# Adjacency list builder: 16-bit copy of the sorted destinations for the row gather, and shorter row and start arithmetic

A Trainium2 kernel in raw Bass, reviewed for correctness before it was run.

## The reference

~~~python
import numpy as np
import jax
import jax.numpy as jnp
def _softmax(x, axis=-1):
    return jax.nn.softmax(x, axis=axis)
def _gelu(x):
    return jax.nn.gelu(x, approximate=True)
def _silu(x):
    return jax.nn.silu(x)
def _sigmoid(x):
    return jax.nn.sigmoid(x)
def _layernorm(x, axis=-1, eps=1e-05):
    m = jnp.mean(x, axis=axis, keepdims=True)
    v = jnp.var(x, axis=axis, keepdims=True)
    return (x - m) / jnp.sqrt(v + eps)
def _scatter_add(tgt, idx, src, axis=0):
    return tgt.at[idx].add(src)
def _segment_sum(src, seg, n):
    return jax.ops.segment_sum(src, seg, n)
kernel_name = 'mk_gnn_resnorm_d2_gnn_r16_bc76da'
def setup_inputs(seed: int=0):
    np.random.seed(seed)
    _w = jnp.asarray
    def _rec_inputs():
        import jax
        import jax.numpy as jnp
        _gk = jax.random.key(seed)
        x = -0.0003713 + 1 * jax.random.normal(jax.random.fold_in(_gk, 1), (6250, 128), jnp.float32)
        _s = jax.random.randint(jax.random.fold_in(_gk, 2), (100000,), 0, 6250, jnp.int32)
        _d = jax.random.randint(jax.random.fold_in(_gk, 3), (100000,), 0, 6250, jnp.int32)
        _loop = jnp.arange(6250, dtype=jnp.int32)
        src = jnp.concatenate([_s, _d, _loop])
        dst = jnp.concatenate([_d, _s, _loop])
        _o = jnp.argsort(dst, stable=True)
        src = src[_o]
        dst = dst[_o]
        edge_attr_16 = 0.000254156 + 0.999948 * jax.random.normal(jax.random.fold_in(_gk, 11), (206250, 16), jnp.float32)
        edge_attr_16_n2 = 0.000254156 + 0.999948 * jax.random.normal(jax.random.fold_in(_gk, 12), (206250, 16), jnp.float32)
        return (x, src, dst, edge_attr_16, edge_attr_16_n2)
    x, src, dst, edge_attr_16, edge_attr_16_n2 = _rec_inputs()
    def _L0_gnn_setup():
        import jax, jax.numpy as jnp
        import numpy as np
        N_NODES = 6250
        N_EDGES = 100000
        D = 128
        K = 5
        ALPHA = 0.1
        key = jax.random.key(seed)
        k1, k2, k3 = jax.random.split(key, 3)
        x = jax.random.normal(k1, (N_NODES, D), dtype=jnp.float32)
        edge_index = jax.random.randint(k2, (2, N_EDGES), 0, N_NODES, dtype=jnp.int64)
        weight = jax.random.normal(k3, (D, D), dtype=jnp.float32) * (1.0 / np.sqrt(D))
        bias = jnp.zeros((D,), dtype=jnp.float32)
        return {'x': x, 'edge_index': edge_index, 'weight': weight, 'bias': bias}
    _L0_gnn_all = _L0_gnn_setup()
    _L0_gnn_in = {k: v for k, v in _L0_gnn_all.items() if k in ('weight', 'bias')}
    del _L0_gnn_all
    def _L1_gnn_setup():
        import jax, jax.numpy as jnp
        import numpy as np
        N = 3125
        E = 50000
        D_IN = 128
        SH = 16
        EA = 16
        H = 8
        DQ = 64
        DK = 64
        DV = 128
        HID = 64
        def _conv_per_edge(x_src, edge_attr, edge_sh, Wang, Wlin, W1, b1, W2):
            rad = jax.nn.relu(edge_attr @ W1 + b1) @ W2
            g = edge_sh @ Wang.T
            return x_src * g @ Wlin * rad
        key = jax.random.key(seed)
        ks = jax.random.split(key, 20)
        g = lambda k, shape, fan: jax.random.normal(k, shape, jnp.float32) / np.sqrt(fan)
        return {'node_attr': jax.random.normal(ks[0], (N, D_IN), jnp.float32), 'edge_attr': jax.random.normal(ks[1], (E, EA), jnp.float32), 'edge_sh': jax.random.normal(ks[2], (E, SH), jnp.float32), 'Wq': g(ks[3], (D_IN, DQ), D_IN), 'Wang_k': g(ks[4], (D_IN, SH), SH), 'Wlin_k': g(ks[5], (D_IN, DK), D_IN), 'W1k': g(ks[6], (EA, HID), EA), 'b1k': jnp.zeros((HID,), jnp.float32), 'W2k': g(ks[7], (HID, DK), HID), 'Wang_v': g(ks[8], (D_IN, SH), SH), 'Wlin_v': g(ks[9], (D_IN, DV), D_IN), 'W1v': g(ks[10], (EA, HID), EA), 'b1v': jnp.zeros((HID,), jnp.float32), 'W2v': g(ks[11], (HID, DV), HID), 'Wdot': g(ks[12], (DQ // H, DK // H), DQ // H), 'Wout': g(ks[13], (DV, DV), DV), 'edge_index': jax.random.randint(ks[14], (2, E), 0, N, jnp.int64)}
    _L1_gnn_all = _L1_gnn_setup()
    _L1_gnn_in = {k: v for k, v in _L1_gnn_all.items() if k in ('Wq', 'Wang_k', 'Wlin_k', 'W1k', 'b1k', 'W2k', 'Wang_v', 'Wlin_v', 'W1v', 'b1v', 'W2v', 'Wdot', 'Wout')}
    del _L1_gnn_all
    return {'x': x, 'src': src, 'dst': dst, 'edge_attr_16': edge_attr_16, 'edge_attr_16_n2': edge_attr_16_n2, 'L0_gnn_weight': _L0_gnn_in['weight'], 'L0_gnn_bias': _L0_gnn_in['bias'], 'L1_gnn_Wq': _L1_gnn_in['Wq'], 'L1_gnn_Wang_k': _L1_gnn_in['Wang_k'], 'L1_gnn_Wlin_k': _L1_gnn_in['Wlin_k'], 'L1_gnn_W1k': _L1_gnn_in['W1k'], 'L1_gnn_b1k': _L1_gnn_in['b1k'], 'L1_gnn_W2k': _L1_gnn_in['W2k'], 'L1_gnn_Wang_v': _L1_gnn_in['Wang_v'], 'L1_gnn_Wlin_v': _L1_gnn_in['Wlin_v'], 'L1_gnn_W1v': _L1_gnn_in['W1v'], 'L1_gnn_b1v': _L1_gnn_in['b1v'], 'L1_gnn_W2v': _L1_gnn_in['W2v'], 'L1_gnn_Wdot': _L1_gnn_in['Wdot'], 'L1_gnn_Wout': _L1_gnn_in['Wout']}
def reference(x, src, dst, edge_attr_16, edge_attr_16_n2, L0_gnn_weight, L0_gnn_bias, L1_gnn_Wq, L1_gnn_Wang_k, L1_gnn_Wlin_k, L1_gnn_W1k, L1_gnn_b1k, L1_gnn_W2k, L1_gnn_Wang_v, L1_gnn_Wlin_v, L1_gnn_W1v, L1_gnn_b1v, L1_gnn_W2v, L1_gnn_Wdot, L1_gnn_Wout):
    import jax
    import jax.numpy as jnp
    def _L0_gnn_ref(x, edge_index, weight, bias):
        import jax, jax.numpy as jnp
        import numpy as np
        N_NODES = 6250
        N_EDGES = 100000
        D = 128
        K = 5
        ALPHA = 0.1
        N = x.shape[0]
        loops = jnp.tile(jnp.arange(N, dtype=edge_index.dtype)[None, :], (2, 1))
        ei = jnp.concatenate([edge_index, loops], axis=1)
        ew = jnp.ones((ei.shape[1],), dtype=x.dtype)
        row, col = (ei[0], ei[1])
        deg = jax.ops.segment_sum(ew, col, num_segments=N)
        dinv = jnp.where(deg > 0, jax.lax.rsqrt(deg), 0.0).astype(x.dtype)
        w = dinv[row] * ew * dinv[col]
        def spmm(h):
            return jax.ops.segment_sum(h[col] * w[:, None], row, num_segments=N)
        x_out = x * ALPHA
        h = x
        coef = (1.0 - ALPHA) / K
        for _ in range(K):
            h = spmm(h)
            x_out = x_out + coef * h
        return x_out @ weight.T + bias
    def _L1_gnn_ref(node_attr, edge_attr, edge_sh, Wq, Wang_k, Wlin_k, W1k, b1k, W2k, Wang_v, Wlin_v, W1v, b1v, W2v, Wdot, Wout, edge_index):
        import jax, jax.numpy as jnp
        import numpy as np
        N = 3125
        E = 50000
        D_IN = 128
        SH = 16
        EA = 16
        H = 8
        DQ = 64
        DK = 64
        DV = 128
        HID = 64
        def _conv_per_edge(x_src, edge_attr, edge_sh, Wang, Wlin, W1, b1, W2):
            rad = jax.nn.relu(edge_attr @ W1 + b1) @ W2
            g = edge_sh @ Wang.T
            return x_src * g @ Wlin * rad
        src, dst = (edge_index[0], edge_index[1])
        n = node_attr.shape[0]
        e = src.shape[0]
        q = (node_attr @ Wq).reshape(n, H, DQ // H)
        x_src = node_attr[src]
        k = _conv_per_edge(x_src, edge_attr, edge_sh, Wang_k, Wlin_k, W1k, b1k, W2k).reshape(e, H, DK // H)
        v = _conv_per_edge(x_src, edge_attr, edge_sh, Wang_v, Wlin_v, W1v, b1v, W2v).reshape(e, H, DV // H)
        alpha = jnp.einsum('ehq,qk,ehk->eh', q[dst], Wdot, k)
        amax = jax.ops.segment_max(alpha, dst, num_segments=n)
        ealpha = jnp.exp(alpha - amax[dst])
        denom = jax.ops.segment_sum(ealpha, dst, num_segments=n)
        attn = ealpha / denom[dst]
        out = jax.ops.segment_sum(attn[..., None] * v, dst, num_segments=n)
        return out.reshape(n, DV) @ Wout
    edge_index = jnp.stack([src, dst])
    x = _layernorm(x + _L0_gnn_ref(x, edge_index, L0_gnn_weight, L0_gnn_bias), axis=-1)
    x = _layernorm(x + _L1_gnn_ref(x, edge_attr_16, edge_attr_16_n2, L1_gnn_Wq, L1_gnn_Wang_k, L1_gnn_Wlin_k, L1_gnn_W1k, L1_gnn_b1k, L1_gnn_W2k, L1_gnn_Wang_v, L1_gnn_Wlin_v, L1_gnn_W1v, L1_gnn_b1v, L1_gnn_W2v, L1_gnn_Wdot, L1_gnn_Wout, edge_index), axis=-1)
    return x
_drawn_inputs = setup_inputs
def setup_inputs(seed=0):
    import zlib
    import numpy as np
    out = dict(_drawn_inputs(seed))
    spreads = {'L0_gnn_bias': (0.0, 0.1), 'L1_gnn_b1k': (0.0, 0.1), 'L1_gnn_b1v': (0.0, 0.1)}
    factors = {}
    for name, (base, spread) in spreads.items():
        noise = np.random.default_rng([zlib.crc32(name.encode()), seed]).standard_normal(out[name].shape)
        drawn = base * np.exp(spread * noise) if base else spread * noise
        out[name] = jnp.asarray(drawn.astype(out[name].dtype))
    for name, factor in factors.items():
        out[name] = (out[name] * factor).astype(out[name].dtype)
    return out
~~~

## The kernel before

This version passed the check below.

Parts that the change does not touch are left out, as marked.

~~~python
from contextlib import ExitStack
import numpy as np
import concourse.bass as bass
from concourse import mybir
F32 = mybir.dt.float32
BF16 = mybir.dt.bfloat16
F16 = mybir.dt.float16
I32 = mybir.dt.int32
F8 = mybir.dt.float8e4
FR = mybir.dt.float32r
U8 = mybir.dt.uint8
U16 = mybir.dt.uint16
ALU = mybir.AluOpType
ACT = mybir.ActivationFunctionType
AX = mybir.AxisListType
P = 128
D = 128
DQ = 64
H = 8
EA = 16
HID = 64
GT = 4
GE = GT * P
HOPS = 5
ALPHA = 0.1
EPS = 1e-5
BIG = 2.0 ** 100
ROW = D + 2 * H
EXACT = 63
SLOTS = 64
HI = 32
WT = 8
WE = WT * P
PER = 16
MARK = 2.0 ** -11
BIT_16 = 88
BIT_SIXTEENTH = 24
SPAN = 64
EARLY_PAIRS = 2
LOW = 4
# ... lines 41 to 44 left out
def semaphores(nc, ctx):
    held = {}
    def sem(name):
        if name not in held:
            held[name] = ctx.enter_context(nc.semaphore(name))
        return held[name]
    return sem
def clear_spent(eng, spent):
    nums = sorted(spent)
    while nums:
# ... lines 55 to 58 left out
        del nums[0:n]
    spent.clear()
def first(k):
    return isinstance(k, int) and k == 0
# ... lines 63 to 69 left out
def program(nc, a, out):
    N = a["n_nodes"]
    NB = a["x"].shape[0] // P
    NP = NB * P
    TILES = a["src_cols"].shape[1]
    G = TILES // GT
    TRASH = NP * NB
    halves = [(0, NB // 2), (NB // 2, NB)]
    T_bytes = nc.dram_tensor("adjacency_bytes", [NP, P * SPAN], U8, kind="Internal").ap()
    T_full = nc.dram_tensor("adjacency_full", [(TRASH + WE) * P, 1], F32, kind="Internal").ap()
    parts = {kind: nc.dram_tensor(f"parts_{kind}", [2 * EA, G * GE], F32, kind="Internal").ap()
             for kind in ("sh", "ea")}
    x1_table = nc.dram_tensor("x1_table", [NP, D], F32, kind="Internal").ap()
    q_first = nc.dram_tensor("q_first", [G * GE + -(-NP // GE) * GE, DQ], F32, kind="Internal").ap()
    q_table = nc.dram_tensor("q_table", [NP, DQ], F32, kind="Internal").ap()
    by_place = {name: nc.dram_tensor(f"{name}_in_order", [NP], F32, kind="Internal").ap() for name in ("dinv", "q_place")}
    in_order = {name: nc.dram_tensor(f"{name}_in_order", [NP, D], F32, kind="Internal").ap() for name in ("feats",)}
    neg_table = nc.dram_tensor("neg_table", [a["chain_dst"].shape[1] // 2, 2 * P], F32, kind="Internal").ap()
    keep_table = nc.dram_tensor("keep_table", [a["chain_dst"].shape[1] // 2, 2 * P], F32, kind="Internal").ap()
    same_row = nc.dram_tensor("same_row", [1, G * GE], F32, kind="Internal").ap()
    sums_table = nc.dram_tensor("sums_table", [G * GE, ROW], F32, kind="Internal").ap()
    next_table = nc.dram_tensor("next_table", [a["tile_dst"].shape[1], ROW], F32, kind="Internal").ap()
    def as_matrix(t):
        return t[0:NP * NP, :].rearrange("(d s) o -> d (s o)", s=NP)
    def by_block(t):
        return t.rearrange("(b p) d -> p b d", p=P)
    with ExitStack() as whole:
        def keep(name, shape, dt=F32):
            return whole.enter_context(nc.sbuf_tensor(name, shape, dt))
# ... lines 99 to 109 left out
        fpos = keep("fpos", [P, a["tile_dst"].shape[1]])
        crowded = keep("crowded", [P, 1], I32)
        spent = []
        sem = semaphores(nc, whole)
        with ExitStack() as lists:
            def listed(name, shape, dt=F32):
                return lists.enter_context(nc.sbuf_tensor("lists_" + name, shape, dt))
            coarse = listed("coarse", [P, G], I32)
            node = listed("node", [P, NB])
            node_half = listed("node_half", [P, NB])
            row_cells = 2 * -(-NB // 2)
            rows_by = [listed("below_row", [P, row_cells]), listed("row_raw", [P, row_cells]), listed("row", [P, row_cells]),
                       listed("row_i", [P, row_cells], I32)]
            find_crowded(nc, a, crowded, spent, coarse, node, node_half, rows_by, NB, G)
            build_by_lists(nc, sem, a, T_bytes, crowded, 0, same_row, ident, dinv, first_edge, last_edge, has_edges, coarse, node,
                           node_half, rows_by, NB, NP, G)
        build_adjacency(nc, sem, a, T_full, F32, parts, crowded, 1, q_first, same_row, ident, dinv, first_edge,
                        last_edge, has_edges, NB, NP, G, TRASH)
        locate_edges(nc, a, spent, ident, dinv, first_edge, last_edge, has_edges, by_place, dinv_s, src_s, fpos, q_place,
                     row_first, row_next, neg_table, keep_table, NB, G)
        with nc.sbuf_tensor("feats_hops", [P, NB, D], F32) as feats:
            propagate(nc, sem, a, T_bytes, crowded, 0, parts, q_first, ident, dinv_s, x_res, feats, by_block, NB, G)
            propagate_full(nc, sem, a, as_matrix(T_full), crowded, 1, in_order["feats"], ident, dinv, x_res, feats, by_block, NB, halves)
            first_layer(nc, a, sem, spent, NB, ident, x_res, feats, dinv_s, x1_table, q_first, q_place, q_table, G)
        edge_attention(nc, a, sem, spent, parts, x1_table, src_s, q_first, same_row, neg_table, keep_table, sums_table, ident,
                       fpos, G)
        last_layer(nc, a, sem, spent, sums_table, next_table, x1_table, ident, row_first, row_next, has_edges, x_res, out, NB, N, G)
def find_crowded(nc, a, crowded, spent, coarse, node, node_half, rows_by, NB, G):
    TILES = a["dst"].shape[1] // P
    with ExitStack() as ctx:
        def sb(name, shape, dt=F32):
            return ctx.enter_context(nc.sbuf_tensor("c_" + name, shape, dt))
        dst = sb("dst", [P, TILES], I32)
        later = sb("later", [P, TILES], I32)
        same = sb("same", [P, TILES])
        node_i = sb("node_i", [P, NB], I32)
        signs = [sb(f"signs{n}", [P, G], BF16) for n in range(2)]
        below_row, row_raw, row, row_i = rows_by
        most = sb("most", [P, 1])
        ones = sb("ones", [P, P])
        over = ctx.enter_context(nc.psum_tensor("c_over", [P, 512], F32))
        loaded = ctx.enter_context(nc.semaphore("c_loaded"))
        compared = ctx.enter_context(nc.semaphore("c_compared"))
        joined = ctx.enter_context(nc.semaphore("c_joined"))
        coarse_in = ctx.enter_context(nc.semaphore("c_coarse_in"))
        numbered = ctx.enter_context(nc.semaphore("c_numbered"))
        signed = ctx.enter_context(nc.semaphore("c_signed"))
        found = ctx.enter_context(nc.semaphore("c_found"))
        spent.extend(held.num for held in (loaded, compared, joined, coarse_in, numbered, signed, found))
        block = ctx.enter_context(nc.Block())
        @block.sync
        def _(sp):
            sp.dma_start(dst[:], a["dst"].rearrange("o (p t) -> (o p) t", p=P)).then_inc(loaded, 16)
            sp.dma_start(coarse[:], a["dst_coarse"].to_broadcast([P, G])).then_inc(coarse_in, 16)
            sp.dma_start(later[:], a["dst_later"].rearrange("o (p t) -> (o p) t", p=P)).then_inc(loaded, 16)
        @block.gpsimd
        def _(pool):
            nc.gpsimd.iota(node_i[:], [[P, NB]], base=0, channel_multiplier=1).then_inc(numbered, 1)
        @block.scalar
        def _(act):
            act.wait_ge(compared, 1)
            nc.scalar.activation(signs[1][:, 0:1], ones[:, 0:1], ACT.Sign).then_inc(signed, 1)
            act.wait_ge(coarse_in, 16)
            act.wait_ge(numbered, 3)
            for b in range(2 * EARLY_PAIRS):
                act.wait_ge(signed, b)
                nc.scalar.activation(signs[b % 2][:], coarse[:], ACT.Sign, bias=node_half[:, b:b + 1], scale=-1.0,
                                     accum_out=below_row[:, b:b + 1]).then_inc(signed, 1)
        @block.tensor
        def _(pe):
            pe.wait_ge(compared, 3)
            nc.tensor.matmul(over[:, 0:1], ones[:], most[:], start=True, stop=True).then_inc(joined, 1)
        @block.vector
        def _(dve):
            nc.vector.memset(ones[:], 1.0).then_inc(compared, 1)
            dve.wait_ge(numbered, 1)
            nc.vector.tensor_copy(node[:], node_i[:]).then_inc(numbered, 1)
            dve.wait_ge(numbered, 2)
            nc.vector.tensor_scalar(node_half[:], node[:], -0.5, None, ALU.add).then_inc(numbered, 1)
            dve.wait_ge(loaded, 32)
            nc.vector.tensor_tensor(same[:], dst[:], later[:], ALU.is_equal).then_inc(compared, 1)
            dve.wait_ge(compared, 2)
            nc.vector.tensor_reduce(most[:], same[:], AX.X, ALU.max).then_inc(compared, 1)
            dve.wait_ge(joined, 1)
            nc.vector.tensor_scalar(crowded[:], over[:, 0:1], 0.5, None, ALU.is_gt).then_inc(compared, 1)
            at = slice(0, 2 * EARLY_PAIRS)
            dve.wait_ge(signed, 1 + 2 * EARLY_PAIRS)
            nc.vector.tensor_scalar(row_raw[:, at], below_row[:, at], 0.5, G / 2 - 1.0, ALU.mult, ALU.add).then_inc(found, 1)
            dve.wait_ge(found, 1)
            nc.vector.tensor_scalar(row[:, at], row_raw[:, at], 0.0, None, ALU.max).then_inc(found, 1)
            nc.vector.tensor_scalar(row_i[:, at], row_raw[:, at], 0.0, None, ALU.max).then_inc(found, 1)
            dve.wait_ge(found, 3)
            dve.wait_ge(compared, 4)
def build_by_lists(nc, sem, a, T, flag, value, same_row, ident, dinv, first_edge, last_edge, has_edges, coarse, node,
                   node_half, rows_by, NB, NP, G):
    LW = -(-NB // 2)
    LO = LOW * LW
    HW = HI // 4
    M = -(-NB // 2)
    BATCH = 32
    NBATCH = P // BATCH
    TILE = 16
    STAGE = 64
    LATE = 8192
# ... lines 214 to 220 left out
    with ExitStack() as ctx:
        def sb(name, shape, kind=F32):
            return ctx.enter_context(nc.sbuf_tensor("lists_" + name, shape, kind))
# ... lines 224 to 229 left out
        iota_hi = sb("iota_hi", [P, HW], I32)
        one_byte = sb("one_byte", [P, 2], I32)
        signs = [sb(f"signs{n}", [P, GE], BF16) for n in range(2)]
        below_row, row_raw, row, row_i = rows_by
        below = sb("below", [P, 2 * M])
        inside = sb("inside", [P, 2 * M])
        start = sb("start", [P, 2 * M])
        start_i = sb("start_i", [P, 2 * M], I32)
        count = sb("count", [P, NB])
        rows = [sb(f"rows{s}", [P, 2, GE], I32) for s in range(2)]
        runs = [sb(f"runs{s}", [P, 2, SLOTS, 2], I32) for s in range(2)]
        valid = [sb(f"valid{s}", [P, 2, SLOTS]) for s in range(2)]
        code = [sb(f"code{s}", [P, 2, SLOTS]) for s in range(2)]
# ... lines 243 to 258 left out
        rows_ps = [ctx.enter_context(nc.psum_tensor(f"lists_rows_ps{r}", [P, 2, 512], F32)) for r in range(2)]
        turn_ps = [ctx.enter_context(nc.psum_tensor(f"lists_turn_ps{s}", [P, 512], F32)) for s in range(2)]
        table_ps = [ctx.enter_context(nc.psum_tensor(f"lists_table_ps{s}", [P, 4, P], I32)) for s in range(2)]
# ... lines 262 to 291 left out
        def _(sp):
            def body():
                sp.dma_start(dst_p[:], a["dst"].rearrange("o (p t) -> (o p) t", p=P)).then_inc(cols_in, 16)
                sp.dma_start(old_p[:], a["dst_before"].rearrange("o (p t) -> (o p) t", p=P)).then_inc(cols_in, 16)
                sp.wait_ge(same_set, 1)
# ... lines 297 to 311 left out
        def _(act):
            def body():
                n_signed = [0]
                def sign(src, n, into, b):
                    if n_signed[0] >= 2:
                        act.wait_ge(signed, n_signed[0] - 1)
                    nc.scalar.activation(signs[n_signed[0] % 2][:, 0:n], src, ACT.Sign, bias=node_half[:, b:b + 1],
                                         scale=-1.0, accum_out=into[:, b:b + 1]).then_inc(signed, 1)
                    n_signed[0] += 1
                def count_rows(m):
                    for b in of_pair[m]:
                        sign(coarse[:], G, below_row, b)
                def count_inside(m, par):
                    sign(rows[m % 2][:, par, :], GE, below, of_pair[m][par])
                def evict(t):
# ... lines 327 to 335 left out
                    if at == 0 and g < 3:
                        act.wait_ge(pads_clear, g + 1)
                    spans = staged[g % 3][:, at * half:(at + 1) * half, :].rearrange("q n c -> q (n c)").bitcast(U16)
                    spans = spans.rearrange("q (s r w) -> q s r w", s=2, w=SPAN // 2)
                    nc.scalar.copy(spans[:, :, :, 0:LW],
# ... lines 341 to 356 left out
        def _(pool):
            def body():
                def fetch_rows(m):
                    if m >= EARLY_PAIRS:
                        pool.wait_ge(row_ready, m + 1 - EARLY_PAIRS)
                    for par, b in enumerate(of_pair[m]):
                        nc.gpsimd.indirect_dma_start(
                            rows[m % 2][:, par, :], None, a["dst"].rearrange("o (g e) -> (o g) e", e=GE),
                            bass.IndirectOffsetOnAxis(ap=row_i[:, b:b + 1], axis=0)).then_inc(rows_got[m % 2], 16)
                def fetch_runs(m):
                    pool.wait_ge(start_ready, m + 1)
                    if m >= 2:
                        pool.wait_ge(coded, m - 1)
                    for par, b in enumerate(of_pair[m]):
                        nc.gpsimd.indirect_dma_start(
                            runs[m % 2][:, par, :, :].rearrange("p e two -> p (e two)"), None, a["pairs"],
                            bass.IndirectOffsetOnAxis(ap=start_i[:, b:b + 1], axis=0)).then_inc(runs_got[m % 2], 16)
                fetch_rows(0)
                nc.gpsimd.memset(ones[:], 1.0).then_inc(pool_step, 1)
# ... lines 376 to 410 left out
        def _(dve):
            def body():
# ... lines 413 to 417 left out
                def find_row(m):
                    at = slice(2 * m, 2 * m + len(of_pair[m]))
                    dve.wait_ge(signed, signed_rows[m])
                    chain(nc.vector.tensor_scalar(row_raw[:, at], below_row[:, at], 0.5, G / 2 - 1.0, ALU.mult, ALU.add))
                    chain(nc.vector.tensor_scalar(row[:, at], row_raw[:, at], 0.0, None, ALU.max))
                    nc.vector.tensor_scalar(row_i[:, at], row_raw[:, at], 0.0, None, ALU.max).then_inc(row_ready, 1)
                def find_start(m):
                    at = slice(2 * m, 2 * m + len(of_pair[m]))
                    dve.wait_ge(signed, signed_inside[m])
                    chain(nc.vector.tensor_scalar(inside[:, at], below[:, at], 0.5, GE / 2.0, ALU.mult, ALU.add))
                    chain(nc.vector.scalar_tensor_tensor(out=start[:, at], in0=row[:, at], scalar=float(GE),
                                                         in1=inside[:, at], op0=ALU.mult, op1=ALU.add))
                    nc.vector.tensor_copy(start_i[:, at], start[:, at]).then_inc(start_ready, 1)
                def list_runs(m):
                    s = m % 2
                    dve.wait_ge(runs_got[s], gathered(m))
                    for par, b in enumerate(of_pair[m]):
                        ins = nc.vector.tensor_scalar(valid[s][:, par, :], runs[s][:, par, :, 1], node[:, b:b + 1], 0.0,
                                                      ALU.is_equal, ALU.add, accum_out=count[:, b:b + 1])
                        ins.then_inc(dve_prep, 1)
# ... lines 438 to 442 left out
                    if m >= 2:
                        dve.wait_ge(turned, m - 1)
                    chain(nc.vector.scalar_tensor_tensor(out=code[s][:], in0=valid[s][:], scalar=-float(LATE),
                                                         in1=runs[s][:, :, :, 0], op0=ALU.mult, op1=ALU.add))
                    n = len(of_pair[m])
                    nc.vector.tensor_copy(code[s][:, 0:n, SLOTS - 1],
                                          self_code[:, 2 * m:2 * m + n]).then_inc(coded, 1)
                def decode(m):
                    s = m % 2
                    dve.wait_ge(turned, m + 1)
                    if m >= 2:
                        dve.wait_ge(hot, NBATCH * (m - 1))
                        dve.wait_ge(hot_by_pool, NBATCH * (m - 1))
                    chain(nc.vector.tensor_scalar(ci[s][:], turn_ps[s][:, 0:P], float(LATE), None, ALU.add))
                    nc.vector.tensor_scalar(word_lo[s], ci[s][:], 8, None, ALU.logical_shift_right)
                    nc.vector.tensor_scalar(odd_lo[s][:], ci[s][:], P, 1, ALU.bitwise_and, ALU.logical_shift_right)
# ... lines 459 to 492 left out
                def clear_pads(s):
                    nc.vector.memset(staged[s][:].rearrange("q n c -> q (n c)").bitcast(I32), 0).then_inc(pads_clear, 1)
                chain(nc.vector.tensor_scalar(self_code[:], node[:], -float(LATE), None, ALU.add))
                chain(nc.vector.memset(one_byte[:], 0))
                for half in range(2):
# ... lines 498 to 517 left out
                    if 0 <= m + 1 < M:
                        decode(m + 1)
                chain(nc.vector.tensor_scalar(deg[:], count[:], 1.0, None, ALU.add))
                nc.vector.tensor_copy(aside[:], aside_i[:]).then_inc(fin, 1)
                chain(nc.vector.tensor_scalar(has_edges[:], count[:], 1.0, None, ALU.is_ge))
                dve.wait_ge(fin, 1)
                chain(nc.vector.tensor_tensor(shift[:], start[:, 0:NB], aside[:], ALU.subtract))
                chain(nc.vector.tensor_tensor(shift[:], shift[:], has_edges[:], ALU.mult))
                chain(nc.vector.tensor_tensor(first_edge[:], shift[:], aside[:], ALU.add))
                chain(nc.vector.scalar_tensor_tensor(out=final[:], in0=start[:, 0:NB], scalar=-1.0, in1=count[:],
                                                     op0=ALU.add, op1=ALU.add))
                chain(nc.vector.tensor_scalar(last_edge[:], final[:], 0.0, None, ALU.max))
                dve.wait_ge(rooted, 1)
                chain(nc.vector.reciprocal(dinv[:], root[:]))
# ... lines 532 to 569 left out
def build_adjacency(nc, sem, a, T_flat, dt, parts, flag, value, q_first, same_row, ident, dinv, first_edge, last_edge,
                    has_edges, NB, NP, G, TRASH):
    TILES = G * GT
    NW = TILES // WT
    NBITS = (NP - 1).bit_length()
    BITS = 2 * NBITS
    MARKED = 9
    EDGE = EA * G * GE // P
    CUT = EDGE // (NW // 2)
    T = T_flat[0:NP * NP, :].rearrange("(d s) o -> d (s o)", s=NP)
    tag = "half_" if dt == F16 else "full_"
    with ExitStack() as ctx:
        def sb(name, shape, kind=F32):
            return ctx.enter_context(nc.sbuf_tensor(tag + name, shape, kind))
# ... lines 584 to 636 left out
        equal = [[ctx.enter_context(nc.psum_tensor(tag + f"equal{r}_{c}", [P, 512], F32)) for c in range(2)]
                 for r in range(2)]
        deg_ps = ctx.enter_context(nc.psum_tensor(tag + "deg_ps", [P, 512], F32))
        pre_ps = ctx.enter_context(nc.psum_tensor(tag + "pre_ps", [P, 512], F32))
        col_ps = ctx.enter_context(nc.psum_tensor(tag + "col_ps", [P, 512], F32))
# ... lines 642 to 671 left out
        def _(sp):
            def body():
# ... lines 674 to 676 left out
                sp.dma_start(dst_i[:], a["dst_cols"]).then_inc(cols_in, 16)
                sp.dma_start(dst_p[:], a["dst"].rearrange("o (p t) -> (o p) t", p=P)).then_inc(cols_in, 16)
                sp.dma_start(old_p[:], a["dst_before"].rearrange("o (p t) -> (o p) t", p=P)).then_inc(cols_in, 16)
                sp.wait_ge(same_set, 1)
# ... lines 681 to 684 left out
                def both_keys(edges, s):
                    sp.dma_start(keys[s][0:NBITS, :],
                                 a["src"][:, edges].to_broadcast([NBITS, WE])).then_inc(row_in[s], 16)
                    sp.dma_start(keys[s][NBITS:BITS, :],
                                 a["dst"][:, edges].to_broadcast([NBITS, WE])).then_inc(row_in[s], 16)
                def load_keys(k, s):
                    w = k * 2 + s
# ... lines 692 to 705 left out
        def _(act):
            def body():
                act.wait_ge(zeros_set, 2)
                for b in range(NB):
                    act.dma_start(T[b * P:(b + 1) * P, :], zeros[:, 0:NP]).then_inc(cleared, 16)
                tail = WE // P
                for t in range(tail):
# ... lines 713 to 724 left out
                halve(0)
                def stored(kind, row):
                    rows = parts[kind][row * EA:(row + 1) * EA, :]
                    return rows.rearrange("f e -> (f e)").rearrange("(p c) -> p c", p=P)
                STORES = [[(n, kind, part_n)] for part_n in range(2) for n, kind in enumerate(("sh", "ea"))]
# ... lines 730 to 933 left out
def propagate(nc, sem, a, T, flag, value, parts, q_first, ident, dinv, x_res, feats, by_block, NB, G):
    RING = 4
    WIDE_RING = 3
    AHEAD = WIDE_RING - 1
    SHARE = 32
    STEPS = 2 * NB
    TOTAL = HOPS * STEPS
    GROUPS = P // 2
    COLS = GROUPS * NB
    CHUNK = COLS // 7
# ... lines 944 to 948 left out
    NQ = len(quads)
    EARLY = COLS // P // 4
    ZERO = PER * P
    SPLITS = G * GE // ZERO
    CUT = EA * G * GE // P // SPLITS
    EVERY = 4
    assert EVERY * SPLITS + RING + 8 <= TOTAL
    with ExitStack() as ctx:
        def sb(name, shape, dt=F32):
            return ctx.enter_context(nc.sbuf_tensor(name, shape, dt))
        ring = [sb(f"t_ring{r}", [P, GROUPS, SPAN], U8) for r in range(RING)]
        wide = [sb(f"t_wide{r}", [P, COLS], FR) for r in range(WIDE_RING)]
        U = [sb(f"scaled{p}", [P, NB, D], FR) for p in range(2)]
        HT = sb("summed_t", [D, NB * P])
        W = [sb(f"rescaled{s}", [P, 4, D]) for s in range(2)]
# ... lines 964 to 968 left out
        acc = [ctx.enter_context(nc.psum_tensor(f"acc{c}", [P, 512], F32)) for c in range(7)]
        turned = ctx.enter_context(nc.psum_tensor("turned", [P, 512], F32))
# ... lines 971 to 1238 left out
def propagate_full(nc, sem, a, T, flag, value, in_order, ident, dinv, x_res, feats, by_block, NB, halves):
    STEPS = 2 * NB
    RING = max(r for r in range(1, 8) if STEPS % r == 0)
    TURNS = STEPS // RING
    WIDE = max(b1 - b0 for b0, b1 in halves) * P
# ... lines 1244 to 1247 left out
    NQ = len(quads)
    with ExitStack() as ctx:
        def sb(name, shape, dt=F32):
            return ctx.enter_context(nc.sbuf_tensor("full_" + name, shape, dt))
        ring = [sb(f"t_ring{r}", [P, WIDE]) for r in range(RING)]
        U = sb("scaled", [P, NB, D])
        HT = sb("summed_t", [D, NB * P])
        S1 = [sb(f"with_loop{s}", [P, 4, D]) for s in range(2)]
        dinv2 = sb("dinv2", [P, NB])
        acc = [ctx.enter_context(nc.psum_tensor(f"full_acc{c}", [P, 512], F32)) for c in range(7)]
        spare = ctx.enter_context(nc.psum_tensor("full_spare", [P, 512], F32))
# ... lines 1259 to 1299 left out
        def _(pe):
            def body():
                def hop(k):
# ... lines 1303 to 1320 left out
                    for q, (b, n) in enumerate(quads):
                        if q >= 2 or not first(k):
                            pe.wait_ge(looped, k * NQ + max(q - 1, 0))
                        for j in range(n):
                            tr = nc.tensor.transpose(turned[q % 2][:, j * P:(j + 1) * P],
# ... lines 1326 to 1360 left out
        def _(dve):
            def body():
# ... lines 1363 to 1367 left out
                def hop(k):
# ... lines 1369 to 1374 left out
                    for q, (b, n) in enumerate(quads):
# ... lines 1376 to 1378 left out
                        if q >= 2 or not first(k):
                            dve.wait_ge(s1_added, k * NQ + max(q - 1, 0))
                        nc.vector.tensor_tensor(S1[q % 2][:, 0:n, :],
                                                turned[q % 2][:, 0:n * P].rearrange("p (b d) -> p b d", d=D),
# ... lines 1383 to 1400 left out
def first_layer(nc, a, whole_sem, spent, NB, ident, x_res, feats, dinv, x1_table, q_out, q_place, q_table, G):
    Q = [(b, min(4, NB - b)) for b in range(0, NB, 4)]
    NQ = len(Q)
    with ExitStack() as ctx:
        def sb(name, shape, dt=F32):
            return ctx.enter_context(nc.sbuf_tensor(f"l0_{name}", shape, dt))
        def pair(name, shape):
            return [sb(f"{name}{s}", shape) for s in range(2)]
        def ps(name):
            return ctx.enter_context(nc.psum_tensor(f"l0_{name}", [P, 512], F32))
        def sem(name):
            held = ctx.enter_context(nc.semaphore(f"l0_{name}"))
# ... lines 1413 to 1456 left out
        def _(sp):
# ... lines 1458 to 1461 left out
            for h in range(H):
                e = DQ // H
                sp.dma_start(wdot[h * e:(h + 1) * e, h * e:(h + 1) * e], a["Wdot"]).then_inc(w_in, 16)
            sp.dma_start(mid_dst[:], a["dst"][:, middle:middle + 1].to_broadcast([P, 1])).then_inc(mid_in, 16)
            for q, (b, n) in enumerate(Q):
                sp.wait_ge(normalised, q + 1)
# ... lines 1468 to 1477 left out
        def _(pool):
# ... lines 1479 to 1488 left out
            nc.gpsimd.indirect_dma_start(
                mid_q[:], None, q_table,
                bass.IndirectOffsetOnAxis(ap=mid_ix[:, 0:1], axis=0)).then_inc(mid_got, 16)
        @block.tensor
        def _(pe):
# ... lines 1494 to 1618 left out
def locate_edges(nc, a, spent, ident, dinv, first_edge, last_edge, has_edges, by_place, dinv_s, src_s, fpos, q_place, row_first,
                 row_next, neg_table, keep_table, NB, G):
    N = G // 2
    C = a["chain_dst"].shape[1]
    B = a["tile_dst"].shape[1] // P
    with ExitStack() as ctx:
        def sb(name, shape, dt=F32):
            return ctx.enter_context(nc.sbuf_tensor(f"s_{name}", shape, dt))
# ... lines 1627 to 1643 left out
        turned = [ctx.enter_context(nc.psum_tensor(f"s_turned{c}", [P, 512], F32)) for c in range(4)]
        order_ps = [ctx.enter_context(nc.psum_tensor(f"s_order_ps{n}", [P, 512], F32)) for n in range(2)]
        src_in = ctx.enter_context(nc.semaphore("s_src_in"))
        place_set = ctx.enter_context(nc.semaphore("s_place_set"))
        out_done = [ctx.enter_context(nc.semaphore(f"s_out_done{n}")) for n in range(2)]
        back_in = [ctx.enter_context(nc.semaphore(f"s_back_in{n}")) for n in range(2)]
        ordered_done = ctx.enter_context(nc.semaphore("s_ordered_done"))
        src_set = ctx.enter_context(nc.semaphore("s_src_set"))
        tiles_in = ctx.enter_context(nc.semaphore("s_tiles_in"))
        chain_in = ctx.enter_context(nc.semaphore("s_chain_in"))
        counted = ctx.enter_context(nc.semaphore("s_counted"))
        steps = ctx.enter_context(nc.semaphore("s_steps"))
        small = ctx.enter_context(nc.semaphore("s_small"))
        kept = ctx.enter_context(nc.semaphore("s_kept"))
        stored = ctx.enter_context(nc.semaphore("s_stored"))
        scanned = ctx.enter_context(nc.semaphore("s_scanned"))
        turn_done = ctx.enter_context(nc.semaphore("s_turn_done"))
        copied = ctx.enter_context(nc.semaphore("s_copied"))
# ... lines 1662 to 1764 left out
def edge_attention(nc, a, whole_sem, spent, parts, x1_table, src_ix, q_first, same_row, neg_table, keep_table, sums_table, ident,
                   fpos, G):
    N = G // 2
    BATCH = 4
    before = list(spent)
    spent.clear()
    NBATCH = -(-N // BATCH)
    LAG = 7
    VR = 8
    XR = 3
    K = 2 * GT
    with ExitStack() as ctx:
        def sb(name, shape, dt=F32):
            return ctx.enter_context(nc.sbuf_tensor(f"e_{name}", shape, dt))
        def pair(name, shape, dt=F32):
            return [sb(f"{name}{s}", shape, dt) for s in range(2)]
        def sem(name):
            held = ctx.enter_context(nc.semaphore(f"e_{name}"))
# ... lines 1783 to 1827 left out
        turn_ps = ctx.enter_context(nc.psum_tensor("e_turn_ps", [P, 2, GE], F32))
        ring_ps = [ctx.enter_context(nc.psum_tensor(f"e_ring_ps{s}", [P, 2, GE], F32)) for s in range(2)]
        q_ps = ctx.enter_context(nc.psum_tensor("e_q_ps", [P, GE], F32))
        score_ps = ctx.enter_context(nc.psum_tensor("e_score_ps", [P, 2 * P], F32))
# ... lines 1832 to 1865 left out
        ITERATIONS = range(-1, N + LAG + 1)
        @block.sync
        def _(sp):
# ... lines 1869 to 1879 left out
            for dst, name in ((wlin_k, "Wlin_k"), (wlin_v, "Wlin_v")):
                sp.dma_start(dst[:], a[name]).then_inc(w_in, 16)
            sp.wait_ge(keys_clear, 1)
            for g in range(2):
# ... lines 1884 to 1910 left out
            def load_flags(n):
# ... lines 1912 to 1916 left out
                for dst, table in ((neg, neg_table), (keep, keep_table)):
                    sp.dma_start(dst[s][:, 0:2 * P],
                                 table[rows, :].unsqueeze(1).to_broadcast([2 * K, H, 2 * P])).then_inc(flag_in[s], 16)
            def store(j):
                sp.wait_ge(a_out, j + 1)
# ... lines 1922 to 1929 left out
            for n, cut in enumerate((w_hi, w_lo)):
                for g in range(2):
                    rows = slice(g * 2 * EA, (g + 1) * 2 * EA)
                    sp.dma_start(gate_w[g * 64 + n:(g + 1) * 64:2, g:4:2, :].bitcast(F32),
                                 cut[rows, 0:2 * D].rearrange("r (n d) -> r n d", d=D).bitcast(F32)).then_inc(stacked, 16)
            load(1)
            for i in ITERATIONS:
# ... lines 1937 to 1945 left out
        def _(pool):
# ... lines 1947 to 1964 left out
            for i in range(N):
                if i >= XR:
                    pool.wait_ge(p_xt, i - XR + 1)
                for g in range(2):
                    for t in range(GT):
                        at = group(i, g) * GT + t
                        nc.gpsimd.indirect_dma_start(
                            x_rows[i % XR][:, g * GT + t, :], None, x1_table,
                            bass.IndirectOffsetOnAxis(ap=src_ix[:, at:at + 1], axis=0)).then_inc(x_got[i % XR], 16)
        @block.tensor
        def _(pe):
# ... lines 1976 to 2174 left out
        def _(dve):
# ... lines 2176 to 2237 left out
            def find_most(n):
# ... lines 2239 to 2243 left out
                nc.vector.tensor_tensor_scan(out=top[:], data0=neg[s][:, 0:2 * P], data1=score_ps[:], initial=-BIG,
                                             op0=ALU.add, op1=ALU.max).then_inc(v_top, 1)
                dve.wait_ge(v_top, n + 1)
                if n >= 1:
                    dve.wait_ge(p_wt, n)
                nc.vector.tensor_tensor_scan(out=most[:, ::-1], data0=neg[s][:, 2 * P:0:-1], data1=top[:, ::-1],
                                             initial=-BIG, op0=ALU.add, op1=ALU.max).then_inc(v_most, 1)
                dve.wait_ge(v_most, n + 1)
                if n >= 1:
# ... lines 2253 to 2278 left out
def last_layer(nc, a, whole_sem, spent, sums_table, next_table, x1_table, ident, row_first, row_next, has_edges, x_res, out,
               NB, nodes, G):
    N = G // 2
    Q = [(b, min(4, NB - b)) for b in range(0, NB, 4)]
    NQ = len(Q)
    PARTS = [(b, min(8, NB - b)) for b in range(0, NB, 8)]
    NPARTS = len(PARTS)
    TILES = G * GT
    K = 2 * GT
    HALF = N // 2
    EVEN = HALF - HALF % 16
    assert 0 < EVEN < HALF
    B = next_table.shape[0] // P
    W = B * P
    PART = HALF * GT
    with ExitStack() as ctx:
        def sb(name, shape, dt=F32):
            return ctx.enter_context(nc.sbuf_tensor(f"o_{name}", shape, dt))
        def sem(name):
            return ctx.enter_context(nc.semaphore(f"o_{name}"))
# ... lines 2299 to 2329 left out
        sum_ps = [ctx.enter_context(nc.psum_tensor(f"o_sum_ps{n}", [P, 512], F32)) for n in range(4)]
        head_ps = [ctx.enter_context(nc.psum_tensor(f"o_head_ps{n}", [P, 512], F32)) for n in range(4)]
# ... lines 2332 to 2378 left out
        def _(pool):
# ... lines 2380 to 2391 left out
            for b in range(NB):
                nc.gpsimd.indirect_dma_start(
                    rows[:, b, :], None, sums_table,
                    bass.IndirectOffsetOnAxis(ap=row_first[:, b:b + 1], axis=0)).then_inc(first_got, 16)
            pool.wait_ge(table_out, 16)
            for p, (b0, size) in enumerate(PARTS):
                for b in range(b0, b0 + size):
                    nc.gpsimd.indirect_dma_start(
                        more[:, b, :], None, next_table,
                        bass.IndirectOffsetOnAxis(ap=row_next[:, b:b + 1], axis=0)).then_inc(next_got[p], 16)
        @block.tensor
        def _(pe):
# ... lines 2404 to 2504 left out
        def _(dve):
# ... lines 2506 to 2515 left out
            nc.vector.tensor_tensor_scan(out=top[:], data0=apart[:, 0:TILES], data1=drop[:], initial=-BIG,
                                         op0=ALU.add, op1=ALU.max).then_inc(steps, 1)
            dve.wait_ge(steps, 1)
            dve.wait_ge(const, 4)
            nc.vector.tensor_tensor_scan(out=most[:, TILES - 1::-1], data0=apart[:, TILES:0:-1], data1=top[:, ::-1],
                                         initial=-BIG, op0=ALU.add, op1=ALU.max).then_inc(steps, 1)
            dve.wait_ge(steps, 2)
            nc.vector.tensor_tensor(drop[:], drop[:], most[:, 0:TILES], ALU.subtract).then_inc(steps, 1)
# ... lines 2524 to 2548 left out
            def merge(p):
# ... lines 2550 to 2565 left out
                chain(last)
                nc.vector.tensor_tensor(rows[:, at, 0:D], rows[:, at, 0:D], more[:, at, 0:D], ALU.add).then_inc(merged, 1)
            def measure(q):
                b, n = Q[q]
# ... lines 2570 to 2607 left out
def kernel(**inputs):
# ... lines 2609 to 2613 left out
    padded = -(-n_edges // (2 * WE)) * 2 * WE
    def rows(v, n):
        return np.concatenate([v, np.zeros((n - v.shape[0],) + v.shape[1:], v.dtype)])
    fill = np.full(padded - n_edges, n_nodes, np.int32)
# ... lines 2618 to 2635 left out
    arrays = {
# ... lines 2637 to 2647 left out
        "bit": np.tile(1 << np.arange((np_rows - 1).bit_length(), dtype=np.int32), 2)[:, None],
        "per_bit": (0.5 ** np.tile(np.arange((np_rows - 1).bit_length(), dtype=np.float32), 2))[:, None],
# ... lines 2650 to 2660 left out
    a = {k: nc.dram_tensor(f"in_{k}", x.shape, _mybir.dt.from_np(x.dtype), kind="ExternalInput").ap()
         for k, x in arrays.items()}
    a["n_nodes"] = n_nodes
    out = nc.dram_tensor("out", (n_nodes, D), F32, kind="ExternalOutput").ap()
# ... lines 2665 to 2668 left out
~~~

## The change

The destination list holds node numbers below 65536, so the pre-pass that looks for crowded pairs now also casts it to uint16 and stores it in an internal DRAM tensor, `dst_short`. The list builder gathers its 512-edge rows from that tensor, which halves the gather traffic and the size of the `rows` buffers. The row search keeps twice the row number in `row2`, clamped in one two-op instruction. The edge start is then written straight to int32 by one `scalar_tensor_tensor`, and its float copy is made once at the end, which takes several short steps out of the Vector engine's serial chain.

~~~diff
--- before.py
+++ after.py
@@ -78,8 +78,9 @@
     T_bytes = nc.dram_tensor("adjacency_bytes", [NP, P * SPAN], U8, kind="Internal").ap()
     T_full = nc.dram_tensor("adjacency_full", [(TRASH + WE) * P, 1], F32, kind="Internal").ap()
     parts = {kind: nc.dram_tensor(f"parts_{kind}", [2 * EA, G * GE], F32, kind="Internal").ap()
              for kind in ("sh", "ea")}
+    dst_short = nc.dram_tensor("dst_short", [1, G * GE], U16, kind="Internal").ap()
     x1_table = nc.dram_tensor("x1_table", [NP, D], F32, kind="Internal").ap()
     q_first = nc.dram_tensor("q_first", [G * GE + -(-NP // GE) * GE, DQ], F32, kind="Internal").ap()
     q_table = nc.dram_tensor("q_table", [NP, DQ], F32, kind="Internal").ap()
     by_place = {name: nc.dram_tensor(f"{name}_in_order", [NP], F32, kind="Internal").ap() for name in ("dinv", "q_place")}
@@ -117,13 +118,12 @@
             coarse = listed("coarse", [P, G], I32)
             node = listed("node", [P, NB])
             node_half = listed("node_half", [P, NB])
             row_cells = 2 * -(-NB // 2)
-            rows_by = [listed("below_row", [P, row_cells]), listed("row_raw", [P, row_cells]), listed("row", [P, row_cells]),
-                       listed("row_i", [P, row_cells], I32)]
-            find_crowded(nc, a, crowded, spent, coarse, node, node_half, rows_by, NB, G)
+            rows_by = [listed("below_row", [P, row_cells]), listed("row2", [P, row_cells]), listed("row_i", [P, row_cells], I32)]
+            find_crowded(nc, a, crowded, spent, coarse, node, node_half, rows_by, dst_short, NB, G)
             build_by_lists(nc, sem, a, T_bytes, crowded, 0, same_row, ident, dinv, first_edge, last_edge, has_edges, coarse, node,
-                           node_half, rows_by, NB, NP, G)
+                           node_half, rows_by, dst_short, NB, NP, G)
         build_adjacency(nc, sem, a, T_full, F32, parts, crowded, 1, q_first, same_row, ident, dinv, first_edge,
                         last_edge, has_edges, NB, NP, G, TRASH)
         locate_edges(nc, a, spent, ident, dinv, first_edge, last_edge, has_edges, by_place, dinv_s, src_s, fpos, q_place,
                      row_first, row_next, neg_table, keep_table, NB, G)
@@ -133,19 +133,20 @@
             first_layer(nc, a, sem, spent, NB, ident, x_res, feats, dinv_s, x1_table, q_first, q_place, q_table, G)
         edge_attention(nc, a, sem, spent, parts, x1_table, src_s, q_first, same_row, neg_table, keep_table, sums_table, ident,
                        fpos, G)
         last_layer(nc, a, sem, spent, sums_table, next_table, x1_table, ident, row_first, row_next, has_edges, x_res, out, NB, N, G)
-def find_crowded(nc, a, crowded, spent, coarse, node, node_half, rows_by, NB, G):
+def find_crowded(nc, a, crowded, spent, coarse, node, node_half, rows_by, dst_short, NB, G):
     TILES = a["dst"].shape[1] // P
     with ExitStack() as ctx:
         def sb(name, shape, dt=F32):
             return ctx.enter_context(nc.sbuf_tensor("c_" + name, shape, dt))
         dst = sb("dst", [P, TILES], I32)
         later = sb("later", [P, TILES], I32)
         same = sb("same", [P, TILES])
+        short = sb("short", [P, TILES], U16)
         node_i = sb("node_i", [P, NB], I32)
         signs = [sb(f"signs{n}", [P, G], BF16) for n in range(2)]
-        below_row, row_raw, row, row_i = rows_by
+        below_row, row2, row_i = rows_by
         most = sb("most", [P, 1])
         ones = sb("ones", [P, P])
         over = ctx.enter_context(nc.psum_tensor("c_over", [P, 512], F32))
         loaded = ctx.enter_context(nc.semaphore("c_loaded"))
@@ -154,15 +155,22 @@
         coarse_in = ctx.enter_context(nc.semaphore("c_coarse_in"))
         numbered = ctx.enter_context(nc.semaphore("c_numbered"))
         signed = ctx.enter_context(nc.semaphore("c_signed"))
         found = ctx.enter_context(nc.semaphore("c_found"))
-        spent.extend(held.num for held in (loaded, compared, joined, coarse_in, numbered, signed, found))
+        dst_in = ctx.enter_context(nc.semaphore("c_dst_in"))
+        shortened = ctx.enter_context(nc.semaphore("c_shortened"))
+        short_out = ctx.enter_context(nc.semaphore("c_short_out"))
+        spent.extend(held.num for held in (loaded, compared, joined, coarse_in, numbered, signed, found, dst_in, shortened,
+                                           short_out))
         block = ctx.enter_context(nc.Block())
         @block.sync
         def _(sp):
-            sp.dma_start(dst[:], a["dst"].rearrange("o (p t) -> (o p) t", p=P)).then_inc(loaded, 16)
+            sp.dma_start(dst[:], a["dst"].rearrange("o (p t) -> (o p) t", p=P)).then_inc(dst_in, 16)
             sp.dma_start(coarse[:], a["dst_coarse"].to_broadcast([P, G])).then_inc(coarse_in, 16)
             sp.dma_start(later[:], a["dst_later"].rearrange("o (p t) -> (o p) t", p=P)).then_inc(loaded, 16)
+            sp.wait_ge(shortened, 1)
+            sp.dma_start(dst_short.rearrange("o (p t) -> (o p) t", p=P), short[:]).then_inc(short_out, 16)
+            sp.wait_ge(short_out, 16)
         @block.gpsimd
         def _(pool):
             nc.gpsimd.iota(node_i[:], [[P, NB]], base=0, channel_multiplier=1).then_inc(numbered, 1)
         @block.scalar
@@ -185,24 +193,25 @@
             dve.wait_ge(numbered, 1)
             nc.vector.tensor_copy(node[:], node_i[:]).then_inc(numbered, 1)
             dve.wait_ge(numbered, 2)
             nc.vector.tensor_scalar(node_half[:], node[:], -0.5, None, ALU.add).then_inc(numbered, 1)
-            dve.wait_ge(loaded, 32)
+            dve.wait_ge(dst_in, 16)
+            nc.vector.tensor_copy(short[:], dst[:]).then_inc(shortened, 1)
+            dve.wait_ge(loaded, 16)
             nc.vector.tensor_tensor(same[:], dst[:], later[:], ALU.is_equal).then_inc(compared, 1)
             dve.wait_ge(compared, 2)
             nc.vector.tensor_reduce(most[:], same[:], AX.X, ALU.max).then_inc(compared, 1)
             dve.wait_ge(joined, 1)
             nc.vector.tensor_scalar(crowded[:], over[:, 0:1], 0.5, None, ALU.is_gt).then_inc(compared, 1)
             at = slice(0, 2 * EARLY_PAIRS)
             dve.wait_ge(signed, 1 + 2 * EARLY_PAIRS)
-            nc.vector.tensor_scalar(row_raw[:, at], below_row[:, at], 0.5, G / 2 - 1.0, ALU.mult, ALU.add).then_inc(found, 1)
+            nc.vector.tensor_scalar(row2[:, at], below_row[:, at], G - 2.0, 0.0, ALU.add, ALU.max).then_inc(found, 1)
             dve.wait_ge(found, 1)
-            nc.vector.tensor_scalar(row[:, at], row_raw[:, at], 0.0, None, ALU.max).then_inc(found, 1)
-            nc.vector.tensor_scalar(row_i[:, at], row_raw[:, at], 0.0, None, ALU.max).then_inc(found, 1)
-            dve.wait_ge(found, 3)
+            nc.vector.tensor_scalar(row_i[:, at], row2[:, at], 0.5, None, ALU.mult).then_inc(found, 1)
+            dve.wait_ge(found, 2)
             dve.wait_ge(compared, 4)
 def build_by_lists(nc, sem, a, T, flag, value, same_row, ident, dinv, first_edge, last_edge, has_edges, coarse, node,
-                   node_half, rows_by, NB, NP, G):
+                   node_half, rows_by, dst_short, NB, NP, G):
     LW = -(-NB // 2)
     LO = LOW * LW
     HW = HI // 4
     M = -(-NB // 2)
@@ -229,15 +238,15 @@
         iota_lo = sb("iota_lo", [P, LW], I32)
         iota_hi = sb("iota_hi", [P, HW], I32)
         one_byte = sb("one_byte", [P, 2], I32)
         signs = [sb(f"signs{n}", [P, GE], BF16) for n in range(2)]
-        below_row, row_raw, row, row_i = rows_by
+        below_row, row2, row_i = rows_by
         below = sb("below", [P, 2 * M])
         inside = sb("inside", [P, 2 * M])
         start = sb("start", [P, 2 * M])
         start_i = sb("start_i", [P, 2 * M], I32)
         count = sb("count", [P, NB])
-        rows = [sb(f"rows{s}", [P, 2, GE], I32) for s in range(2)]
+        rows = [sb(f"rows{s}", [P, 2, GE], U16) for s in range(2)]
         runs = [sb(f"runs{s}", [P, 2, SLOTS, 2], I32) for s in range(2)]
         valid = [sb(f"valid{s}", [P, 2, SLOTS]) for s in range(2)]
         code = [sb(f"code{s}", [P, 2, SLOTS]) for s in range(2)]
         ci = [sb(f"ci{s}", [P, P], I32) for s in range(2)]
@@ -360,9 +369,9 @@
                     if m >= EARLY_PAIRS:
                         pool.wait_ge(row_ready, m + 1 - EARLY_PAIRS)
                     for par, b in enumerate(of_pair[m]):
                         nc.gpsimd.indirect_dma_start(
-                            rows[m % 2][:, par, :], None, a["dst"].rearrange("o (g e) -> (o g) e", e=GE),
+                            rows[m % 2][:, par, :], None, dst_short.rearrange("o (g e) -> (o g) e", e=GE),
                             bass.IndirectOffsetOnAxis(ap=row_i[:, b:b + 1], axis=0)).then_inc(rows_got[m % 2], 16)
                 def fetch_runs(m):
                     pool.wait_ge(start_ready, m + 1)
                     if m >= 2:
@@ -417,18 +426,16 @@
                     dve.wait_ge(dve_prep, done[0])
                 def find_row(m):
                     at = slice(2 * m, 2 * m + len(of_pair[m]))
                     dve.wait_ge(signed, signed_rows[m])
-                    chain(nc.vector.tensor_scalar(row_raw[:, at], below_row[:, at], 0.5, G / 2 - 1.0, ALU.mult, ALU.add))
-                    chain(nc.vector.tensor_scalar(row[:, at], row_raw[:, at], 0.0, None, ALU.max))
-                    nc.vector.tensor_scalar(row_i[:, at], row_raw[:, at], 0.0, None, ALU.max).then_inc(row_ready, 1)
+                    chain(nc.vector.tensor_scalar(row2[:, at], below_row[:, at], G - 2.0, 0.0, ALU.add, ALU.max))
+                    nc.vector.tensor_scalar(row_i[:, at], row2[:, at], 0.5, None, ALU.mult).then_inc(row_ready, 1)
                 def find_start(m):
                     at = slice(2 * m, 2 * m + len(of_pair[m]))
                     dve.wait_ge(signed, signed_inside[m])
                     chain(nc.vector.tensor_scalar(inside[:, at], below[:, at], 0.5, GE / 2.0, ALU.mult, ALU.add))
-                    chain(nc.vector.scalar_tensor_tensor(out=start[:, at], in0=row[:, at], scalar=float(GE),
-                                                         in1=inside[:, at], op0=ALU.mult, op1=ALU.add))
-                    nc.vector.tensor_copy(start_i[:, at], start[:, at]).then_inc(start_ready, 1)
+                    nc.vector.scalar_tensor_tensor(out=start_i[:, at], in0=row2[:, at], scalar=GE / 2.0,
+                                                   in1=inside[:, at], op0=ALU.mult, op1=ALU.add).then_inc(start_ready, 1)
                 def list_runs(m):
                     s = m % 2
                     dve.wait_ge(runs_got[s], gathered(m))
                     for par, b in enumerate(of_pair[m]):
@@ -517,8 +524,9 @@
                         dve.wait_ge(pool_const, 4)
                     if 0 <= m + 1 < M:
                         decode(m + 1)
                 chain(nc.vector.tensor_scalar(deg[:], count[:], 1.0, None, ALU.add))
+                nc.vector.tensor_copy(start[:], start_i[:])
                 nc.vector.tensor_copy(aside[:], aside_i[:]).then_inc(fin, 1)
                 chain(nc.vector.tensor_scalar(has_edges[:], count[:], 1.0, None, ALU.is_ge))
                 dve.wait_ge(fin, 1)
                 chain(nc.vector.tensor_tensor(shift[:], start[:, 0:NB], aside[:], ALU.subtract))
~~~

## The check

The check is the build for the chip, then a run in the instruction-level simulator with its race detector on. The run must end, and the outputs must be finite and agree with the reference within bounds. The ways it can end:

A. it passes
B. a data race: two accesses to the same memory (SBUF, PSUM or DRAM) that nothing orders, a PSUM bank conflict among them
C. a semaphore race: a wait that different increments can meet, or an increment or clear that is not ordered with a wait and can change what the wait sees
D. deadlock or hang: instructions wait on each other for ever, whether the build finds the cycle, the simulator stops, or the run times out
E. NaN or inf turns up in an output or on the way
F. wrong values: finite, but they differ from the reference by more than the check allows
G. a read of memory that was never written or still holds another tile's data, or an access out of bounds
H. the build refuses the kernel: no space, an operand or instruction that the hardware rules do not allow, or a check of the builder such as low-precision accumulation
I. the chip stops the program with an error

## The review, before the run

**`dst_short`, the new DRAM hand-over.** The DVE writes `short` after `dve.wait_ge(dst_in, 16)`, and that semaphore now belongs to the `dst` load alone. SP waits `shortened >= 1`, stores, and then runs `sp.wait_ge(short_out, 16)` before its part of the block ends. The Pool gathers come in the next block. The old code already relied on the block boundary for `row_i`, which the DVE wrote and Pool read in `fetch_rows(0)` with no wait. The same boundary therefore covers SP's completed store and the release of `short`.

**Shapes.** 206250 edges pad to 206848, so G = 404 and there are 1616 tiles. `short` is [128, 1616] and `dst_short` rearranges to the same shape. The gather view is [404, 512] uint16 with 1024-byte rows. Source and destination dtypes agree, so no cast is asked of the DMA. Coverage is complete if `a["dst"]` has G*GE elements, as the old gather by `row_i` implied.

**Semaphores in `find_crowded`.**
- `loaded` now gets one DMA and is waited at 16.
- `compared` still goes 1 to 4, with PE at 3 and the last wait at 4; the cast increments `shortened` instead.
- `found` gets two increments and is waited at 1 and 2.
- The three new semaphores are in `spent`.

**Numerics.** `below_row` is 2c − G, so `row2` = max(2c − 2, 0), twice the old `row`. `row_i` = `row2`·0.5 is exact. `start_i` = `row2`·256 + inside equals row·512 + inside, at most about 206848, which is below 2^24. The largest node number is the padding value 6250, exact through fp32 and in uint16. Sign reads uint16 values as it read int32 ones.

**List builder ordering.** `row2` is chained before `row_i` reads it, and `inside` is chained before `start_i`. `row_ready` and `start_ready` still rise once per pair. The gathers wait on the same counts, so reuse of `rows[m % 2]` keeps its protection. Fewer chain steps per pair are harmless as long as `chain` counts through `done[0]`, as its visible wait does. The late copy only reads `start_i`, so it cannot collide with Pool's index reads.

**Tail copy, the least trusted place.** `nc.vector.tensor_copy(start[:], start_i[:])` carries no increment of its own. The next DVE instruction, the `aside` copy, increments `fin`, and `dve.wait_ge(fin, 1)` stands before the first read of `start`. The Trainium skill's VectorE page says that same-engine read-after-write needs a semaphore or an intervening op. Here the in-order queue puts the `start` copy ahead of the one that signals. `decode` already issues `word_lo` without an increment in the same style. The copy's own input is settled by `chain` on `deg`.

The copy also covers all 2·M = 50 columns, while NB = 49 and the last pair writes only column 48 (`len(of_pair[m])` is 1). Column 49 of `start_i` therefore has no visible writer. It is read as int32, so even a NaN fill pattern converts to a finite float. Every shown consumer takes `start[:, 0:NB]`, so the value goes nowhere. Only a check that tracks unwritten integer bytes would object; a NaN fill by itself would not. `start[:, 0:NB]` and `start_i[:, 0:NB]` would be cleaner.

**Names and legality.** `row` and `row_raw` are gone from both unpackings, and no shown line still uses them. A float `scalar_tensor_tensor` with int32 output is an ordinary convert on write. An int32-to-uint16 `tensor_copy` in SBUF is legal. The pre-pass adds 3232 bytes per partition, and `rows` shrinks by 4096.

A 0.81, B 0.04, C 0.02, D 0.01, E 0.01, F 0.03, G 0.05, H 0.03, I 0.00

Forecast: A.

## The result

The version read memory that it had not written, or went out of bounds.

~~~text
RuntimeError: Attempt to read data for sbuf tensor lists_start_i (id: 47) accessed memory that's potentially conflicting with
  - c_signs0 (line 141, 
~~~

## The repair

A later version passed the same check. Against the failing version:

~~~diff
--- before.py
+++ after.py
@@ -519,19 +519,19 @@
                         clear_pads(2)
                     if m == 0:
                         dve.wait_ge(cols_in, 32)
                         nc.vector.tensor_tensor(same_f[:], dst_p[:], old_p[:], ALU.is_equal).then_inc(same_set, 1)
                     if m == -1:
                         dve.wait_ge(pool_const, 4)
                     if 0 <= m + 1 < M:
                         decode(m + 1)
                 chain(nc.vector.tensor_scalar(deg[:], count[:], 1.0, None, ALU.add))
-                nc.vector.tensor_copy(start[:], start_i[:])
+                nc.vector.tensor_copy(start[:, 0:NB], start_i[:, 0:NB])
                 nc.vector.tensor_copy(aside[:], aside_i[:]).then_inc(fin, 1)
                 chain(nc.vector.tensor_scalar(has_edges[:], count[:], 1.0, None, ALU.is_ge))
                 dve.wait_ge(fin, 1)
                 chain(nc.vector.tensor_tensor(shift[:], start[:, 0:NB], aside[:], ALU.subtract))
                 chain(nc.vector.tensor_tensor(shift[:], shift[:], has_edges[:], ALU.mult))
                 chain(nc.vector.tensor_tensor(first_edge[:], shift[:], aside[:], ALU.add))
                 chain(nc.vector.scalar_tensor_tensor(out=final[:], in0=start[:, 0:NB], scalar=-1.0, in1=count[:],
                                                      op0=ALU.add, op1=ALU.add))
                 chain(nc.vector.tensor_scalar(last_edge[:], final[:], 0.0, None, ALU.max))
~~~

## Why

The fault is one line of the list builder's tail: `nc.vector.tensor_copy(start[:], start_i[:])`. It reads every column of `start_i`, and the last column has no writer.

The sizes show it. `start_i` is declared as `sb("start_i", [P, 2 * M], I32)` with `M = -(-NB // 2)`. The graph has 6250 nodes, so 128-row blocks give NB = 49, M = 25 and 50 columns. The only shown writer is `find_start`, through `at = slice(2 * m, 2 * m + len(of_pair[m]))`. Trips m = 0 to 23 write columns 0 to 47. Trip m = 24 has a single block and writes column 48, so column 49 is never written.

The bytes under that column are not fresh. `find_crowded` opens its own `ExitStack` and allocates `c_signs0` there, a [P, G] BF16 tensor that the Sign activations write. That stack closes when the function returns, and only afterwards does `build_by_lists` allocate `lists_start_i`. The message names both tensors: the read of `lists_start_i` touched memory that still counts as `c_signs0`. The message does not name a column, but the repair's success fits this: writing columns 0 to 48 took those bytes over, and column 49 stayed with the earlier tensor.

The version before the change never met this. It computed float `start[:, at]` per pair, copied it to `start_i[:, at]`, and at the end read only `start[:, 0:NB]`. The change reversed the direction of the copy and moved it to the tail, where the width became the whole allocation.

The repair changes that line alone: `nc.vector.tensor_copy(start[:, 0:NB], start_i[:, 0:NB])`. The 49 columns read are exactly the 49 written, so the unwritten read is gone. This is a cure, not a silencing, and nothing that was needed is lost. After the repair column 49 of `start` has no shown writer either, yet that version passed, in line with the shown consumers, which take `start[:, 0:NB]`.

The rest of the change stayed as it was in the passing version: `dst_short`, the uint16 `rows`, `row2`, the fused `start_i` arithmetic and the new semaphores. None of it is part of the fault.

The evidence leaves two small things open. The message is cut off, so other tensors may also lie under the column, and the part shown does not print the failing instruction. The definition of `of_pair` and the padding of `x` are left out. Since the repair changes something only when 2·M exceeds NB, its success shows that NB is odd, as computed.

## On a chip

Probably no harm on a chip, and this was not run on one: the copy would turn leftover `c_signs0` bytes into a float in column 49 of `start`, and every shown consumer stops at `start[:, 0:NB]`. This rests on the code, and on the repaired version passing with no shown writer for that column.

## The review in hindsight

The review found the cause and then forecast A, with only 0.05 on G. It stated that "Column 49 of `start_i` therefore has no visible writer" and even wrote down the slices that became the repair.

The step that went wrong is "Only a check that tracks unwritten integer bytes would object; a NaN fill by itself would not." It assumed that the column would hold fresh fill, and it judged the read by whether the value could reach an output. It did not ask whose bytes had been there before.

The code answers that question. The `c_` tensors of `find_crowded` live in its own `ExitStack`, which closes before `build_by_lists` allocates `start_i`, so the new tensor can land on their space. The review had itself mentioned "the release of `short`" at that same boundary. A checker that follows ownership of bytes refuses such a read whatever the dtype and wherever the value goes. An unwritten column that is certainly read should have carried most of the weight in the forecast.

## What to carry to other kernels

When a change replaces per-trip slices with one whole-tensor operation, compare the tensor's allocated width with the union of the slices written, and count the last odd trip. A size rounded up to pairs can leave a column that no trip fills when the count is odd. A read of such a column can fail the simulator's check even if nothing uses the value, because the space may still belong to a tensor released earlier.
